# Node mixing layers, edge aggregation and top-1 expert feed-forward

A Trainium2 kernel in Tile, and a series of changes to it. Each change is traced through the code, then its result is given.

The kernel keeps 6250 node rows in `X` and works through them in 13 groups of up to 512 rows, with four layers of attention by a 256-wide context and a GELU feed-forward. Between these steps `edges()` loads edge rows, sums rows of equal source with a matmul and scatter-adds them into four DRAM tables, in 208 batches. A graph layer and a router follow; the last stage then gathers 128 rows for each of 80 expert slots, applies that expert and scatters the rows to `out`. `tc.manual_schedule()` leaves each engine's instructions in code order, and semaphores come from the recorded reads and writes of each tile. A tile takes one of its tag's slots at its first write and gives it back after its last reader; PSUM is split into six `mm` banks and two `seg` banks.

## The inputs

The reference program's inputs, by name, type and shape:

~~~text
x: float32 [6250, 256]
src: int32 [106250]
dst: int32 [106250]
edge_attr_64: float32 [106250, 64]
L0_gnn_u: float32 [64, 128]
L0_gnn_W1: float32 [448, 512]
L0_gnn_b1: float32 [512]
L0_gnn_W2: float32 [512, 256]
L0_gnn_b2: float32 [256]
L0_mix_Wq: float32 [4, 256, 256]
L0_mix_Wk: float32 [4, 256, 256]
L0_mix_Wv: float32 [4, 256, 256]
L0_mix_Wo: float32 [4, 256, 256]
L0_mix_bo: float32 [4, 256]
L0_mix_ln1_g: float32 [4, 256]
L0_mix_ln1_b: float32 [4, 256]
L0_mix_W1: float32 [4, 256, 1024]
L0_mix_b1: float32 [4, 1024]
L0_mix_W2: float32 [4, 1024, 256]
L0_mix_b2: float32 [4, 256]
L0_mix_ln2_g: float32 [4, 256]
L0_mix_ln2_b: float32 [4, 256]
L0_ffn_router_w: float32 [32, 256]
L0_ffn_router_b: float32 [32]
L0_ffn_W1: float32 [32, 256, 64]
L0_ffn_b1: float32 [32, 64]
L0_ffn_W2: float32 [32, 64, 256]
L0_ffn_b2: float32 [32, 256]
~~~

## The kernel

This version passes the check below.

~~~python
from contextlib import ExitStack
import numpy as np
import concourse.bass as bass
import concourse.tile as tile
from concourse import mybir
from concourse._compat import with_exitstack
from concourse.masks import make_identity
F32 = mybir.dt.float32
I32 = mybir.dt.int32
U32 = mybir.dt.uint32
AF = mybir.ActivationFunctionType
ALU = mybir.AluOpType
AX = mybir.AxisListType
PSUM = bass.MemoryType.PSUM
DRAM = bass.MemoryType.DRAM
P = 128
N = 6250
D = 256
E = 106250
DE = 64
NT = (N + P - 1) // P
NG = (N + 511) // 512
HEADS, DH = 8, 32
DEPTH = 4
FF = 1024
NHB = FF // P
GH = 512
NX = 32
XH = 64
EPS = 1e-5
QK_SCALE = DH ** -0.25
ET = (E + P - 1) // P
EB = 4
NEB = (ET + EB - 1) // EB
CB = 2
NTAB = 4
TROWS = 6400
TDUMP = NT * P
SLOTS = N // P + NX
XROWS = NT * P
C_G1, C_B1, C_G2, C_B2 = 0, 8, 16, 24
C_F1 = 32
C_GB = 64
C_U = 68
NCOL = 69
@with_exitstack
def graph_layer_kernel(ctx, tc, x, src, edge, cols, rows, rwt, gw1, gw2, wq, wk, wv, wo, w1, w2, xw1, xw2, out):
    nc = tc.nc
    ctx.enter_context(tc.manual_schedule())
    dram = ctx.enter_context(tc.tile_pool(name="dram", bufs=1, space=DRAM))
    const = ctx.enter_context(tc.tile_pool(name="const", bufs=1))
    psum = ctx.enter_context(tc.tile_pool(name="psum", bufs=6, space=PSUM))
    def bank(dtype=F32):
        return psum.tile([P, 512], dtype, name="mm")
    def bank2():
        return psum.tile([P, 2, 512], F32, name="seg", bufs=2)
    ident = const.tile([P, P], F32, name="ident")
    make_identity(nc, ident)
    eps = const.tile([P, 1], F32, name="eps")
    nc.vector.memset(eps, EPS)
    col = const.tile([P, NCOL], F32, name="col")
    nc.sync.dma_start(out=col, in_=cols)
    expert = const.tile([P, NT], F32, name="expert")
    rank = const.tile([P, NT], F32, name="rank")
    run = const.tile([P, NX], F32, name="run")
    tabs = [dram.tile([TROWS, DE + 1], F32, name=f"tab{i}") for i in range(NTAB)]
    x1d = dram.tile([XROWS, D], F32, name="x1d")
    def group(g):
        i0 = 4 * g
        n = min(4, NT - i0)
        r = min(P, N - i0 * P)
        return i0, n, r, i0 * P, min(512, N - i0 * P)
    def pairs(n):
        return [(j, min(2, n - j)) for j in range(0, n, 2)]
    def row_bcast(pool, i0, n, name):
        t = pool.tile([P, n], F32, name=name)
        nc.sync.dma_start(out=t, in_=rows[:, i0:i0 + n].to_broadcast([P, n]))
        return t
    def node_rows(t, i0, n, r):
        return t[i0 * P:i0 * P + (n - 1) * P + r, :].rearrange("(j p) d -> p j d", p=r)
    def layernorm(small, n, r, source, dest):
        st = small.tile([P, 4, 6], F32, name="st")
        mv = small.tile([P, 4, 2], F32, name="mv")
        sd = small.tile([P, 4], F32, name="sd")
        rs = small.tile([P, 4], F32, name="rs")
        for j in range(n):
            nc.vector.bn_stats(out=st[:r, j, :], in_=source(j))
            nc.vector.bn_aggr(out=mv[:r, j, :], in_=st[:r, j, :])
        nc.scalar.activation(sd[:r, :n], mv[:r, :n, 1], AF.Sqrt, bias=eps[:r], scale=1.0)
        nc.vector.reciprocal(rs[:r, :n], sd[:r, :n])
        for j in range(n):
            nc.vector.tensor_scalar(out=dest(j), in0=source(j), scalar1=mv[:r, j, 0:1], scalar2=rs[:r, j:j + 1],
                                    op0=ALU.subtract, op1=ALU.mult)
    def transposed(hT, z, n, r, cnt, gcol=None, bcol=None):
        for k in range(2):
            ps = bank()
            for j in range(n):
                nc.tensor.transpose(ps[:, j * P:j * P + r], z[j][:r, k * P:(k + 1) * P], ident[:r, :r])
            if gcol is None:
                nc.scalar.copy(hT[:, k, :cnt], ps[:, :cnt])
            else:
                nc.scalar.activation(hT[:, k, :cnt], ps[:, :cnt], AF.Identity,
                                     bias=col[:, bcol + k:bcol + k + 1], scale=col[:, gcol + k:gcol + k + 1])
    with ExitStack() as body:
        small = body.enter_context(tc.tile_pool(name="small", bufs=3))
        state = body.enter_context(tc.tile_pool(name="state", bufs=1))
        wff = body.enter_context(tc.tile_pool(name="wff", bufs=1))
        ffp = body.enter_context(tc.tile_pool(name="ffp", bufs=1))
        X = state.tile([P, NT, D], F32, name="X")
        qT = state.tile([P, 2, N], F32, name="qT")
        M = state.tile([P, 2, D], F32, name="M")
        FFW, BO, B2 = {}, {}, {}
        def load_w1(l):
            FFW["w1", l] = wff.tile([P, 2, FF], F32, name="w1")
            nc.sync.dma_start(out=FFW["w1", l], in_=w1[l].rearrange("(k p) f -> p k f", p=P))
        def load_w2(l):
            FFW["w2", l] = wff.tile([P, NHB, D], F32, name="w2")
            nc.sync.dma_start(out=FFW["w2", l], in_=w2[l].rearrange("(k p) c -> p k c", p=P))
            B2[l] = row_bcast(wff, (DEPTH + l) * D, D, "b2")
        def load_wo(l):
            FFW["wo", l] = wff.tile([P, 2, D], F32, name="wo")
            nc.sync.dma_start(out=FFW["wo", l], in_=wo[l].rearrange("(k p) c -> p k c", p=P))
        def load_bo(l):
            BO[l] = row_bcast(wff, l * D, D, "bo")
        Z2, HT2 = {}, {}
        def attn_out(l, g):
            i0, n, r, t0, cnt = group(g)
            for j0, m in pairs(n):
                ps = bank().rearrange("p (j d) -> p j d", j=2)
                for j in range(m):
                    c0 = t0 + (j0 + j) * P
                    for k in range(2):
                        nc.tensor.matmul(ps[:r, j, :], qT[:, k, c0:c0 + r], M[:, k, :], start=(k == 0), stop=(k == 1))
                xs = X[:r, i0 + j0:i0 + j0 + m, :]
                nc.vector.tensor_tensor(out=xs, in0=ps[:r, :m, :], in1=xs, op=ALU.add)
                nc.vector.tensor_tensor(out=xs, in0=xs, in1=BO[l][:r].unsqueeze(1).to_broadcast([r, m, D]), op=ALU.add)
            z = [ffp.tile([P, D], F32, name="z2", bufs=4) for _ in range(n)]
            layernorm(small, n, r, lambda j: X[:r, i0 + j, :], lambda j: z[j][:r])
            Z2[g] = z
        def attn_out_t(l, g):
            i0, n, r, t0, cnt = group(g)
            HT2[g] = ffp.tile([P, 2, 512], F32, name="hT2")
            transposed(HT2[g], Z2.pop(g), n, r, cnt, C_G2 + 2 * l, C_B2 + 2 * l)
        HID = {}
        def ff_in(l, g):
            i0, n, r, t0, cnt = group(g)
            h, w = HT2.pop(g), FFW["w1", l]
            HID[g] = []
            for b in range(NHB):
                ps = bank()
                for k in range(2):
                    nc.tensor.matmul(ps[:, :cnt], w[:, k, b * P:(b + 1) * P], h[:, k, :cnt], start=(k == 0), stop=(k == 1))
                hid = ffp.tile([P, 512], F32, name="hid", bufs=NHB)
                c = C_F1 + l * NHB + b
                nc.scalar.activation(hid[:, :cnt], ps[:, :cnt], AF.Gelu, bias=col[:, c:c + 1], scale=1.0)
                HID[g].append(hid)
        def ff_out(l, g):
            i0, n, r, t0, cnt = group(g)
            hid, w = HID.pop(g), FFW["w2", l]
            for j0, m in pairs(n):
                ps = bank().rearrange("p (j d) -> p j d", j=2)
                for j in range(m):
                    c0 = (j0 + j) * P
                    for b in range(NHB):
                        nc.tensor.matmul(ps[:r, j, :], hid[b][:, c0:c0 + r], w[:, b, :], start=(b == 0), stop=(b == NHB - 1))
                xs = X[:r, i0 + j0:i0 + j0 + m, :]
                nc.vector.tensor_tensor(out=xs, in0=ps[:r, :m, :], in1=xs, op=ALU.add)
                nc.vector.tensor_tensor(out=xs, in0=xs, in1=B2[l][:r].unsqueeze(1).to_broadcast([r, m, D]), op=ALU.add)
        with ExitStack() as mix:
            wqp = mix.enter_context(tc.tile_pool(name="wqp", bufs=1))
            ap = mix.enter_context(tc.tile_pool(name="ap", bufs=1))
            ep = mix.enter_context(tc.tile_pool(name="ep", bufs=2))
            for g in range(NG):
                i0, n, r, t0, cnt = group(g)
                nc.sync.dma_start(out=X[:r, i0:i0 + n, :], in_=node_rows(x, i0, n, r))
                if g == 0:
                    WQ = {}
                    def load_wqkv(l):
                        t = wqp.tile([P, 2, 3 * D], F32, name="wqkv")
                        for i, w in enumerate((wq, wv, wk)):
                            nc.sync.dma_start(out=t[:, :, i * D:(i + 1) * D], in_=w[l].rearrange("(k p) c -> p k c", p=P))
                        WQ[l] = t
                    load_wqkv(0)
            srci = ep.tile([P, ET], I32, name="srci", bufs=1)
            srcf = ep.tile([P, ET], F32, name="srcf", bufs=1)
            nc.sync.dma_start(out=srci, in_=src)
            nc.vector.tensor_copy(srcf, srci)
            dumpi = ep.tile([P, 1], I32, name="dumpi", bufs=1)
            dump = ep.tile([P, 1], F32, name="dump", bufs=1)
            nc.gpsimd.iota(dumpi, pattern=[[0, 1]], base=TDUMP, channel_multiplier=1)
            nc.vector.tensor_copy(dump, dumpi)
            earlier = ep.tile([P, P], F32, name="earlier", bufs=1)
            nc.gpsimd.memset(earlier, 1.0)
            nc.gpsimd.affine_select(out=earlier, in_=earlier, compare_op=ALU.is_gt, fill=0.0, base=0,
                                    pattern=[[-1, P]], channel_multiplier=1)
            zero = ep.tile([P, 10 * (DE + 1)], F32, name="zero", bufs=1)
            nc.vector.memset(zero, 0.0)
            for t in tabs:
                tv = t.rearrange("(q p r) c -> q p (r c)", q=TROWS // (P * 10), p=P)
                for q in range(TROWS // (P * 10)):
                    nc.sync.dma_start(out=tv[q], in_=zero)
            nc.sync.dma_start(out=x1d[N:XROWS, :], in_=zero[:XROWS - N, :D])
            EDGE, EQ = {}, {}
            steps = {"load": 0, "match": 0, "add": 0}
            def edge_load():
                b = steps["load"]
                if b >= NEB:
                    return
                t0 = b * EB
                m = min(CB * EB, ET - t0)
                t = ep.tile([P, CB * EB, DE + 1], F32, name="edge", bufs=3)
                nc.sync.dma_start(out=t[:, :m, :DE], in_=edge[:, t0:t0 + m, :])
                nc.vector.memset(t[:, :m, DE:], 1.0)
                for i in range(CB):
                    EDGE[b + i] = t[:, i * EB:(i + 1) * EB, :]
                steps["load"] = b + CB
            def edge_match():
                b = steps["match"]
                if b >= NEB:
                    return
                steps["match"] += 1
                t0 = b * EB
                m = min(EB, ET - t0)
                idx = srcf[:, t0:t0 + m]
                ps = psum.tile([P, EB, P], F32, name="seg", bufs=2)
                for i in range(m):
                    nc.tensor.transpose(ps[:, i, :], srcf[:, t0 + i:t0 + i + 1].to_broadcast([P, P]), ident)
                eq = ep.tile([P, EB, P], F32, name="eq")
                nc.vector.tensor_tensor(out=eq[:, :m], in0=ps[:, :m], in1=idx.unsqueeze(2).to_broadcast([P, m, P]),
                                        op=ALU.is_equal)
                again = ep.tile([P, EB, P], F32, name="again", bufs=1)
                nc.vector.tensor_tensor(out=again[:, :m], in0=eq[:, :m], in1=earlier.unsqueeze(1).to_broadcast([P, m, P]),
                                        op=ALU.mult)
                a = ep.tile([P, EB], F32, name="a")
                nc.vector.tensor_reduce(out=a[:, :m], in_=again[:, :m], axis=AX.X, op=ALU.max)
                nc.vector.scalar_tensor_tensor(out=a[:, :m], in0=idx, scalar=dump, in1=a[:, :m],
                                               op0=ALU.subtract, op1=ALU.mult)
                row = ep.tile([P, EB], I32, name="row", bufs=4)
                nc.vector.tensor_tensor(out=row[:, :m], in0=idx, in1=a[:, :m], op=ALU.subtract)
                EQ[b] = (eq, row, m)
            def edge_add():
                b = steps["add"]
                if b >= steps["match"]:
                    return
                steps["add"] += 1
                eq, row, m = EQ.pop(b)
                e = EDGE.pop(b)
                ps = psum.tile([P, EB, DE + 1], F32, name="seg", bufs=2)
                for i in range(m):
                    nc.tensor.matmul(ps[:, i, :], eq[:, i, :], e[:, i, :], start=True, stop=True)
                s = ep.tile([P, EB, DE + 1], F32, name="s", bufs=4)
                nc.scalar.copy(s[:, :m], ps[:, :m])
                for i in range(m):
                    nc.gpsimd.indirect_dma_start(
                        out=tabs[i], out_offset=bass.IndirectOffsetOnAxis(ap=row[:, i:i + 1], axis=0),
                        in_=s[:, i, :], in_offset=None, compute_op=ALU.add)
            def edges():
                edge_add()
                if steps["match"] + CB >= steps["load"]:
                    edge_load()
                edge_match()
            edge_load()
            edge_load()
            Z1, HT1, KVQ = {}, {}, {}
            ctxt = {}
            def norm1(g):
                i0, n, r, t0, cnt = group(g)
                z = [ap.tile([P, D], F32, name="z1", bufs=4) for _ in range(n)]
                layernorm(small, n, r, lambda j: X[:r, i0 + j, :], lambda j: z[j][:r])
                Z1[g] = z
            def norm1_t(l, g):
                i0, n, r, t0, cnt = group(g)
                HT1[g] = ap.tile([P, 2, 512], F32, name="hT1")
                transposed(HT1[g], Z1.pop(g), n, r, cnt, C_G1 + 2 * l, C_B1 + 2 * l)
            def qkv(l, g):
                i0, n, r, t0, cnt = group(g)
                h, w = HT1.pop(g), WQ[l]
                kps = []
                gm = small.tile([P, 2], F32, name="gm")
                for b in range(2):
                    ps = bank()
                    for k in range(2):
                        c = 2 * D + b * P
                        nc.tensor.matmul(ps[:, :cnt], w[:, k, c:c + P], h[:, k, :cnt], start=(k == 0), stop=(k == 1))
                    nc.vector.tensor_reduce(out=gm[:, b:b + 1], in_=ps[:, :cnt], axis=AX.X, op=ALU.max)
                    kps.append(ps)
                alpha = None
                if g:
                    mx = small.tile([P, 2], F32, name="mx")
                    nc.vector.tensor_tensor(out=mx, in0=gm, in1=ctxt["m"], op=ALU.max)
                    alpha = small.tile([P, 2], F32, name="alpha")
                    nc.vector.tensor_tensor(out=alpha, in0=ctxt["m"], in1=mx, op=ALU.subtract)
                    nc.scalar.activation(alpha, alpha, AF.Exp, scale=QK_SCALE)
                else:
                    mx = gm
                ctxt["m"] = mx
                nb = small.tile([P, 2], F32, name="nb")
                nc.vector.tensor_scalar(out=nb, in0=mx, scalar1=-QK_SCALE, scalar2=None, op0=ALU.mult)
                ks = small.tile([P, 2], F32, name="ks")
                ek = []
                for b in range(2):
                    t = ap.tile([P, 512], F32, name="ek", bufs=2)
                    nc.scalar.activation(t[:, :cnt], kps[b][:, :cnt], AF.Exp, bias=nb[:, b:b + 1], scale=QK_SCALE,
                                         accum_out=ks[:, b:b + 1])
                    ek.append(t)
                if g:
                    nc.vector.tensor_tensor(out=ctxt["l"], in0=ctxt["l"], in1=alpha, op=ALU.mult)
                    nc.vector.tensor_tensor(out=ctxt["l"], in0=ctxt["l"], in1=ks, op=ALU.add)
                else:
                    ctxt["l"] = small.tile([P, 2], F32, name="l", bufs=2)
                    nc.vector.tensor_copy(ctxt["l"], ks)
                qs, vs = [], []
                for j in range(n):
                    ps = bank()
                    for k in range(2):
                        nc.tensor.matmul(ps[:r], h[:, k, j * P:j * P + r], w[:, k, :2 * D], start=(k == 0), stop=(k == 1))
                    v = ap.tile([P, D], F32, name="v", bufs=4)
                    nc.scalar.copy(v[:r], ps[:r, D:])
                    q = ap.tile([P, HEADS, DH], F32, name="q", bufs=4)
                    qp = ps[:r, :D].rearrange("p (h d) -> p h d", h=HEADS)
                    qm = small.tile([P, HEADS], F32, name="qm")
                    nc.vector.tensor_reduce(out=qm[:r], in_=qp, axis=AX.X, op=ALU.max)
                    nc.vector.tensor_tensor(out=q[:r], in0=qp, in1=qm[:r].unsqueeze(2).to_broadcast([r, HEADS, DH]),
                                            op=ALU.subtract)
                    nc.scalar.activation(q[:r], q[:r], AF.Exp, scale=QK_SCALE)
                    qs.append(q)
                    vs.append(v)
                for j in range(n):
                    q = qs[j]
                    sm = small.tile([P, HEADS], F32, name="sm")
                    nc.vector.tensor_reduce(out=sm[:r], in_=q[:r], axis=AX.X, op=ALU.add)
                    nc.vector.reciprocal(sm[:r], sm[:r])
                    nc.vector.tensor_tensor(out=q[:r], in0=q[:r], in1=sm[:r].unsqueeze(2).to_broadcast([r, HEADS, DH]),
                                            op=ALU.mult)
                KVQ[g] = (ek, vs, qs, alpha)
            def context(g):
                i0, n, r, t0, cnt = group(g)
                ek, vs, qs, alpha = KVQ.pop(g)
                kt = []
                for b in range(2):
                    ps = bank()
                    for j in range(n):
                        nc.tensor.transpose(ps[:r, j * P:(j + 1) * P], ek[b][:, j * P:j * P + r], ident)
                    t = ap.tile([P, 512], F32, name="kt", bufs=2)
                    nc.vector.tensor_copy(t[:r, :n * P], ps[:r, :n * P])
                    kt.append(t)
                for k in range(2):
                    ps = bank()
                    for j in range(n):
                        q = qs[j].rearrange("p h d -> p (h d)")
                        nc.tensor.transpose(ps[:, j * P:j * P + r], q[:r, k * P:(k + 1) * P], ident[:r, :r])
                    nc.scalar.copy(qT[:, k, t0:t0 + cnt], ps[:, :cnt])
                ps = bank()[:, :D].rearrange("p (b c) -> p b c", b=2)
                for b in range(2):
                    for j in range(n):
                        nc.tensor.matmul(ps[:, b, :], kt[b][:r, j * P:(j + 1) * P], vs[j][:r, b * P:(b + 1) * P],
                                         start=(j == 0), stop=(j == n - 1))
                if g == 0:
                    ctxt["C"] = ap.tile([P, 2, P], F32, name="C")
                    nc.vector.tensor_copy(ctxt["C"], ps)
                else:
                    for b in range(2):
                        nc.vector.scalar_tensor_tensor(out=ctxt["C"][:, b], in0=ctxt["C"][:, b], scalar=alpha[:, b:b + 1],
                                                       in1=ps[:, b], op0=ALU.mult, op1=ALU.add)
            heads = ap.tile([P, P], F32, name="heads")
            nc.vector.memset(heads, 0.0)
            for h in range(P // DH):
                nc.vector.memset(heads[h * DH:(h + 1) * DH, h * DH:(h + 1) * DH], 1.0)
            def context_out(l):
                rl = small.tile([P, 2], F32, name="rl")
                nc.vector.reciprocal(rl, ctxt["l"])
                C = ctxt["C"]
                ps = bank()
                for b in range(2):
                    nc.vector.scalar_tensor_tensor(out=C[:, b], in0=C[:, b], scalar=rl[:, b:b + 1], in1=heads,
                                                   op0=ALU.mult, op1=ALU.mult)
                    nc.tensor.transpose(ps[:, b * P:(b + 1) * P], C[:, b], ident)
                CT = ap.tile([P, 2, P], F32, name="CT")
                nc.vector.tensor_copy(CT, ps[:, :2 * P].rearrange("p (b c) -> p b c", b=2))
                ps = bank().rearrange("p (b c) -> p b c", b=2)
                for b in range(2):
                    nc.tensor.matmul(ps[:, b], CT[:, b], FFW["wo", l][:, b, :], start=True, stop=True)
                nc.vector.tensor_copy(M, ps)
            def start(g):
                i0, n, r, t0, cnt = group(g)
                layernorm(small, n, r, lambda j: X[:r, i0 + j, :], lambda j: X[:r, i0 + j, :])
                norm1(g)
            start(0)
            load_wo(0)
            load_bo(0)
            load_w1(0)
            load_w2(0)
            for g in range(NG):
                norm1_t(0, g)
                if g + 1 < NG:
                    start(g + 1)
                if g:
                    context(g - 1)
                qkv(0, g)
                edges()
            context(NG - 1)
            for l in range(DEPTH - 1):
                context_out(l)
                load_wqkv(l + 1)
                attn_out(l, 0)
                attn_out_t(l, 0)
                load_wo(l + 1)
                attn_out(l, 1)
                for g in range(NG):
                    ff_in(l, g)
                    edges()
                    if g + 1 < NG:
                        attn_out_t(l, g + 1)
                    else:
                        load_w1(l + 1)
                    ff_out(l, g)
                    norm1(g)
                    edges()
                    if g:
                        context(g - 1)
                    edges()
                    if g + 2 < NG:
                        attn_out(l, g + 2)
                    elif g + 2 == NG:
                        load_bo(l + 1)
                    norm1_t(l + 1, g)
                    edges()
                    qkv(l + 1, g)
                    edges()
                load_w2(l + 1)
                context(NG - 1)
            while steps["add"] < NEB:
                edges()
            l = DEPTH - 1
            context_out(l)
        with ExitStack() as gs:
            gw = gs.enter_context(tc.tile_pool(name="gw", bufs=1))
            gp = gs.enter_context(tc.tile_pool(name="gp", bufs=1))
            gwx = gw.tile([P, 2, GH], F32, name="gwx")
            gwe = gw.tile([DE, GH], F32, name="gwe")
            gwu = gw.tile([P, GH], F32, name="gwu")
            gwo = gw.tile([P, GH // P, D], F32, name="gwo")
            nc.sync.dma_start(out=gwx, in_=gw1[0:D, :].rearrange("(k p) h -> p k h", p=P))
            nc.sync.dma_start(out=gwe, in_=gw1[D:D + DE, :])
            nc.sync.dma_start(out=gwu, in_=gw1[D + DE:, :])
            nc.sync.dma_start(out=gwo, in_=gw2.rearrange("(k p) c -> p k c", p=P))
            gb2 = row_bcast(gw, 2 * DEPTH * D, D, "gb2")
            rb = row_bcast(gw, (2 * DEPTH + 1) * D, NX, "rb")
            rw = gw.tile([P, 2, NX], F32, name="rw")
            nc.sync.dma_start(out=rw, in_=rwt.rearrange("(k p) e -> p k e", p=P))
            gb1 = gw.tile([P, GH // P], F32, name="gb1")
            ps = bank()
            for b in range(GH // P):
                nc.tensor.matmul(ps[:, b:b + 1], gwu[:, b * P:(b + 1) * P], col[:, C_U:C_U + 1], start=True, stop=True)
            nc.vector.tensor_tensor(out=gb1, in0=ps[:, :GH // P], in1=col[:, C_GB:C_GB + GH // P], op=ALU.add)
            experts = gw.tile([P, NX], F32, name="experts")
            nc.gpsimd.iota(experts, pattern=[[1, NX]], base=0, channel_multiplier=0, allow_small_or_imprecise_dtypes=True)
            before = gw.tile([P, P], F32, name="before")
            nc.gpsimd.memset(before, 1.0)
            nc.gpsimd.affine_select(out=before, in_=before, compare_op=ALU.is_gt, fill=0.0, base=0,
                                    pattern=[[1, P]], channel_multiplier=-1)
            ones = gw.tile([P, P], F32, name="ones")
            nc.vector.memset(ones, 1.0)
            nc.vector.memset(run, 0.0)
            nc.vector.memset(rank, 0.0)
            nc.vector.memset(expert, -1.0)
            XT, ZX, AGG, GHID, Z3 = {}, {}, {}, {}, {}
            def graph_load(g):
                i0, n, r, t0, cnt = group(g)
                xt = gp.tile([P, 4, D], F32, name="xt", bufs=2)
                nc.sync.dma_start(out=xt[:r, :n, :], in_=node_rows(x, i0, n, r))
                tb = gp.tile([P, NTAB, 4, DE + 1], F32, name="tb")
                for i in range(NTAB):
                    nc.sync.dma_start(out=tb[:r, i, :n, :], in_=node_rows(tabs[i], i0, n, r))
                XT[g] = (xt, tb)
            def graph_in(g):
                i0, n, r, t0, cnt = group(g)
                xt, tb = XT[g]
                zx = [gp.tile([P, D], F32, name="zx", bufs=4) for _ in range(n)]
                layernorm(small, n, r, lambda j: xt[:r, j, :], lambda j: zx[j][:r])
                nc.vector.tensor_tensor(out=tb[:r, 0:2, :n], in0=tb[:r, 0:2, :n], in1=tb[:r, 2:4, :n], op=ALU.add)
                nc.vector.tensor_tensor(out=tb[:r, 0, :n], in0=tb[:r, 0, :n], in1=tb[:r, 1, :n], op=ALU.add)
                rc = small.tile([P, 4], F32, name="rc")
                nc.vector.tensor_scalar(out=rc[:r, :n], in0=tb[:r, 0, :n, DE], scalar1=1.0, scalar2=None, op0=ALU.max)
                nc.vector.reciprocal(rc[:r, :n], rc[:r, :n])
                ag = gp.tile([P, 4, DE], F32, name="ag")
                nc.vector.tensor_tensor(out=ag[:r, :n], in0=tb[:r, 0, :n, :DE],
                                        in1=rc[:r, :n].unsqueeze(2).to_broadcast([r, n, DE]), op=ALU.mult)
                ZX[g], AGG[g] = zx, ag
            def graph_hidden(g):
                i0, n, r, t0, cnt = group(g)
                xT = gp.tile([P, 2, 512], F32, name="xT")
                transposed(xT, ZX.pop(g), n, r, cnt)
                ag = AGG.pop(g)
                ps = bank()
                for j in range(n):
                    nc.tensor.transpose(ps[:DE, j * P:j * P + r], ag[:r, j, :], ident[:r, :r])
                aT = gp.tile([DE, 512], F32, name="aT")
                nc.vector.tensor_copy(aT[:, :cnt], ps[:DE, :cnt])
                GHID[g] = []
                for b in range(GH // P):
                    ps = bank()
                    for k in range(2):
                        nc.tensor.matmul(ps[:, :cnt], gwx[:, k, b * P:(b + 1) * P], xT[:, k, :cnt], start=(k == 0), stop=False)
                    nc.tensor.matmul(ps[:, :cnt], gwe[:, b * P:(b + 1) * P], aT[:, :cnt], start=False, stop=True)
                    h = gp.tile([P, 512], F32, name="gh", bufs=GH // P)
                    nc.scalar.activation(h[:, :cnt], ps[:, :cnt], AF.Relu, bias=gb1[:, b:b + 1], scale=1.0)
                    GHID[g].append(h)
            def graph_out(g):
                i0, n, r, t0, cnt = group(g)
                xt, _ = XT.pop(g)
                h = GHID.pop(g)
                for j0, m in pairs(n):
                    ps = bank().rearrange("p (j d) -> p j d", j=2)
                    for j in range(m):
                        c0 = (j0 + j) * P
                        for b in range(GH // P):
                            nc.tensor.matmul(ps[:r, j, :], h[b][:, c0:c0 + r], gwo[:, b, :], start=(b == 0), stop=(b == GH // P - 1))
                    xs = X[:r, i0 + j0:i0 + j0 + m, :]
                    nc.vector.tensor_tensor(out=xs, in0=ps[:r, :m, :], in1=xs, op=ALU.add)
                    nc.vector.tensor_tensor(out=xs, in0=xs, in1=gb2[:r].unsqueeze(1).to_broadcast([r, m, D]), op=ALU.add)
                    nc.vector.tensor_tensor(out=xs, in0=xs, in1=xt[:r, j0:j0 + m, :], op=ALU.add)
                nc.sync.dma_start(out=node_rows(x1d, i0, n, r), in_=X[:r, i0:i0 + n, :])
                z = [gp.tile([P, D], F32, name="z3", bufs=4) for _ in range(n)]
                layernorm(small, n, r, lambda j: X[:r, i0 + j, :], lambda j: z[j][:r])
                Z3[g] = z
            def route(g):
                i0, n, r, t0, cnt = group(g)
                z = Z3.pop(g)
                zT = gp.tile([P, 2, 512], F32, name="zT")
                transposed(zT, z, n, r, cnt)
                for j in range(n):
                    i = i0 + j
                    ps = bank()
                    for k in range(2):
                        nc.tensor.matmul(ps[:r, :NX], zT[:, k, j * P:j * P + r], rw[:, k, :], start=(k == 0), stop=(k == 1))
                    lg = gp.tile([P, NX], F32, name="lg", bufs=2)
                    nc.vector.tensor_tensor(out=lg[:r], in0=ps[:r, :NX], in1=rb[:r], op=ALU.add)
                    top = small.tile([P, 8], F32, name="top")
                    at = small.tile([P, 8], U32, name="at")
                    ef = expert[:r, i:i + 1]
                    nc.vector.max(out=top[:r], in_=lg[:r])
                    nc.vector.max_index(out=at[:r], in_max=top[:r], in_values=lg[:r])
                    nc.vector.tensor_copy(ef, at[:r, 0:1])
                    oh = gp.tile([P, NX], F32, name="oh", bufs=2)[:r]
                    nc.vector.tensor_scalar(out=oh, in0=experts[:r], scalar1=ef, scalar2=None, op0=ALU.is_equal)
                    ps = bank()
                    nc.tensor.matmul(ps[:r, :NX], before[:r, :r], oh, start=True, stop=True)
                    nc.tensor.matmul(ps[:, NX:2 * NX], ones[:r, :], oh, start=True, stop=True)
                    rk = gp.tile([P, NX], F32, name="rk", bufs=2)
                    nc.vector.tensor_tensor(out=rk[:r], in0=ps[:r, :NX], in1=run[:r], op=ALU.add)
                    nc.vector.tensor_tensor(out=rk[:r], in0=rk[:r], in1=oh, op=ALU.mult)
                    nc.vector.tensor_reduce(out=rank[:r, i:i + 1], in_=rk[:r], axis=AX.X, op=ALU.add)
                    nc.vector.tensor_tensor(out=run, in0=ps[:, NX:2 * NX], in1=run, op=ALU.add)
            attn_out(l, 0)
            attn_out_t(l, 0)
            graph_load(0)
            attn_out(l, 1)
            for g in range(NG):
                ff_in(l, g)
                graph_in(g)
                if g + 1 < NG:
                    attn_out_t(l, g + 1)
                if g:
                    graph_out(g - 1)
                if g + 1 < NG:
                    graph_load(g + 1)
                ff_out(l, g)
                if g + 2 < NG:
                    attn_out(l, g + 2)
                graph_hidden(g)
                if g:
                    route(g - 1)
            graph_out(NG - 1)
            route(NG - 1)
    small = ctx.enter_context(tc.tile_pool(name="small2", bufs=3))
    mp = ctx.enter_context(tc.tile_pool(name="mp", bufs=1))
    ld = ctx.enter_context(tc.tile_pool(name="ld", bufs=8))
    lanes = mp.tile([P, P], F32, name="lanes")
    nc.gpsimd.iota(lanes, pattern=[[1, P]], base=0, channel_multiplier=0, allow_small_or_imprecise_dtypes=True)
    tokv = mp.tile([P, NT], F32, name="tokv")
    nc.gpsimd.iota(tokv, pattern=[[P, NT]], base=-N, channel_multiplier=1, allow_small_or_imprecise_dtypes=True)
    cnt_i = mp.tile([P, NX], I32, name="cnt_i")
    nc.vector.tensor_scalar(out=cnt_i, in0=run, scalar1=float(P - 1), scalar2=None, op0=ALU.add)
    nc.vector.tensor_scalar(out=cnt_i, in0=cnt_i, scalar1=7, scalar2=None, op0=ALU.arith_shift_right)
    tiles = mp.tile([P, NX], F32, name="tiles")
    nc.vector.tensor_copy(tiles, cnt_i)
    ends = mp.tile([P, NX], F32, name="ends")
    one_row = mp.tile([P, NX], F32, name="one_row")
    nc.vector.memset(one_row, 1.0)
    nc.vector.tensor_tensor_scan(out=ends, data0=one_row, data1=tiles, initial=0.0, op0=ALU.mult, op1=ALU.add)
    offs = mp.tile([P, NX], F32, name="offs")
    nc.vector.tensor_tensor(out=offs, in0=ends, in1=tiles, op=ALU.subtract)
    nc.vector.tensor_scalar(out=offs, in0=offs, scalar1=float(P), scalar2=None, op0=ALU.mult)
    ge = mp.tile([P, SLOTS, NX], F32, name="ge")
    nc.vector.tensor_tensor(out=ge, in0=ends.unsqueeze(1).to_broadcast([P, SLOTS, NX]),
                            in1=lanes[:, :SLOTS].unsqueeze(2).to_broadcast([P, SLOTS, NX]), op=ALU.is_le)
    et = mp.tile([P, SLOTS], F32, name="et")
    nc.vector.tensor_reduce(out=et, in_=ge, axis=AX.X, op=ALU.add)
    ei = mp.tile([P, SLOTS], I32, name="ei")
    nc.vector.tensor_scalar(out=ei, in0=et, scalar1=float(NX - 1), scalar2=None, op0=ALU.min)
    onehot = mp.tile([P, NT, NX], F32, name="onehot")
    nc.vector.tensor_tensor(out=onehot, in0=lanes[:, :NX].unsqueeze(1).to_broadcast([P, NT, NX]),
                            in1=expert.unsqueeze(2).to_broadcast([P, NT, NX]), op=ALU.is_equal)
    nc.vector.tensor_tensor(out=onehot, in0=onehot, in1=offs.unsqueeze(1).to_broadcast([P, NT, NX]), op=ALU.mult)
    pos = mp.tile([P, NT], F32, name="pos")
    nc.vector.tensor_reduce(out=pos, in_=onehot, axis=AX.X, op=ALU.add)
    posi = mp.tile([P, NT], I32, name="posi")
    nc.vector.tensor_tensor(out=posi, in0=pos, in1=rank, op=ALU.add)
    hi_i = mp.tile([P, NT], I32, name="hi_i")
    lo_i = mp.tile([P, NT], I32, name="lo_i")
    nc.vector.tensor_scalar(out=hi_i, in0=posi, scalar1=7, scalar2=None, op0=ALU.arith_shift_right)
    nc.vector.tensor_scalar(out=lo_i, in0=posi, scalar1=P - 1, scalar2=None, op0=ALU.bitwise_and)
    hi = mp.tile([P, NT], F32, name="hi")
    lo = mp.tile([P, NT], F32, name="lo")
    nc.vector.tensor_copy(hi, hi_i)
    nc.vector.tensor_copy(lo, lo_i)
    sps = bank()
    for i in range(NT):
        r = min(P, N - i * P)
        a = small.tile([P, P], F32, name="a")
        b = small.tile([P, SLOTS], F32, name="b")
        nc.vector.tensor_scalar(out=a[:r], in0=lanes[:r], scalar1=lo[:r, i:i + 1], scalar2=None, op0=ALU.is_equal)
        nc.vector.tensor_scalar(out=b[:r], in0=lanes[:r, :SLOTS], scalar1=hi[:r, i:i + 1], scalar2=tokv[:r, i:i + 1],
                                op0=ALU.is_equal, op1=ALU.mult)
        nc.tensor.matmul(sps[:, :SLOTS], a[:r], b[:r], start=(i == 0), stop=(i == NT - 1))
    tok = mp.tile([P, SLOTS], I32, name="tok")
    nc.vector.tensor_scalar(out=tok, in0=sps[:, :SLOTS], scalar1=float(N), scalar2=None, op0=ALU.add)
    hbuf = [mp.tile([XH + 1, P], F32, name=f"xh{i}") for i in range(3)]
    for t in hbuf:
        nc.vector.memset(t[XH:, :], 1.0)
    G, ZT, HX = {}, {}, {}
    def expert_load(s):
        xg = ld.tile([P, D], F32, name="xg")
        nc.gpsimd.indirect_dma_start(out=xg, out_offset=None, in_=x1d,
                                     in_offset=bass.IndirectOffsetOnAxis(ap=tok[:, s:s + 1], axis=0))
        e = nc.sync.value_load(ei[0:1, s:s + 1], min_val=0, max_val=NX - 1)
        wa = ld.tile([P, 2, XH], F32, name="wa")
        nc.sync.dma_start(out=wa, in_=xw1[bass.ds(e, 1), :, :].rearrange("o (p k) h -> p (o k) h", k=2))
        wb = ld.tile([XH + 1, D + 1], F32, name="wb")
        nc.sync.dma_start(out=wb, in_=xw2[bass.ds(e, 1), :, :].rearrange("o h c -> (o h) c"))
        G[s] = (xg, wa, wb)
    def expert_norm(s):
        xg = G[s][0]
        ZT[s] = z = ld.tile([P, D], F32, name="z")
        layernorm(small, 1, P, lambda j: xg, lambda j: z)
    def expert_norm_t(s):
        zv = ZT[s].rearrange("p (c k) -> p c k", k=2)
        ps = bank()
        for k in range(2):
            nc.tensor.transpose(ps[:, k * P:(k + 1) * P], zv[:, :, k], ident)
        ZT[s] = zT = ld.tile([P, 2, P], F32, name="zT")
        nc.scalar.copy(zT, ps[:, :2 * P].rearrange("p (k c) -> p k c", k=2))
    def expert_hidden(s):
        xg, wa, wb = G[s]
        zT = ZT.pop(s)
        ps = bank()
        for k in range(2):
            nc.tensor.matmul(ps[:XH, :P], wa[:, k, :], zT[:, k, :], start=(k == 0), stop=(k == 1))
        h = hbuf[s % 3]
        nc.scalar.activation(h[:XH, :], ps[:XH, :P], AF.Relu, bias=wb[:XH, D:D + 1], scale=1.0)
        HX[s] = h
    def expert_out(s):
        xg, wa, wb = G.pop(s)
        h = HX.pop(s)
        ps = bank()
        nc.tensor.matmul(ps[:, :D], h, wb[:, :D], start=True, stop=True)
        o = ld.tile([P, D], F32, name="o")
        nc.vector.scalar_tensor_tensor(out=o, in0=ps[:, :D], scalar=0.0, in1=xg, op0=ALU.max, op1=ALU.add)
        st = nc.gpsimd.indirect_dma_start(out=out, out_offset=bass.IndirectOffsetOnAxis(ap=tok[:, s:s + 1], axis=0),
                                          in_=o, in_offset=None, bounds_check=N - 1, oob_is_err=False)
        tc.declare_no_dep(st.ins, group="out", reason="rows of other nodes")
        tc.add_to_no_dep_group("out", st.ins)
    ahead = 4
    for s in range(ahead):
        expert_load(s)
    for s in range(SLOTS + 3):
        if s + ahead < SLOTS:
            expert_load(s + ahead)
        if s >= 3:
            expert_out(s - 3)
        if 2 <= s < SLOTS + 2:
            expert_hidden(s - 2)
        if 1 <= s < SLOTS + 1:
            expert_norm_t(s - 1)
        if s < SLOTS:
            expert_norm(s)
def _laid_out(i):
    src = np.concatenate([i["src"], np.full(P * ET - E, N, i["src"].dtype)]).reshape(P, ET)
    edge = i["edge_attr_64"]
    edge = np.concatenate([edge, np.zeros((P * ET - E, DE), edge.dtype)]).reshape(P, ET, DE)
    def cols(a):
        return np.asarray(a).reshape(-1, P).T
    col = np.concatenate([cols(i[f"L0_mix_{n}"]) for n in ("ln1_g", "ln1_b", "ln2_g", "ln2_b", "b1")]
                         + [cols(i["L0_gnn_b1"]), cols(i["L0_gnn_u"][0])], axis=1)
    row = np.concatenate([np.asarray(i[n]).reshape(-1)
                          for n in ("L0_mix_bo", "L0_mix_b2", "L0_gnn_b2", "L0_ffn_router_b")])[None]
    b1 = np.asarray(i["L0_ffn_b1"])
    xw2 = np.concatenate([i["L0_ffn_W2"], i["L0_ffn_b2"][:, None, :]], axis=1)
    xw2 = np.concatenate([xw2, np.concatenate([b1, np.zeros((NX, 1), b1.dtype)], axis=1)[:, :, None]], axis=2)
    return {
        "x": i["x"], "src": src, "edge": edge, "cols": col, "rows": row, "rwt": np.asarray(i["L0_ffn_router_w"]).T,
        "gw1": i["L0_gnn_W1"], "gw2": i["L0_gnn_W2"], "wq": i["L0_mix_Wq"], "wk": i["L0_mix_Wk"], "wv": i["L0_mix_Wv"],
        "wo": i["L0_mix_Wo"], "w1": i["L0_mix_W1"], "w2": i["L0_mix_W2"], "xw1": i["L0_ffn_W1"], "xw2": xw2,
    }
def kernel(**inputs):
    import concourse.bacc as bacc
    from concourse.bass_utils import run_bass_kernel_spmd
    nc = bacc.Bacc("TRN2", target_bir_lowering=False, num_devices=1)
    arrays, args = {}, []
    for name, a in _laid_out(inputs).items():
        a = np.ascontiguousarray(a)
        arrays[f"in_{name}"] = a
        args.append(nc.dram_tensor(f"in_{name}", a.shape, mybir.dt.from_np(a.dtype), kind="ExternalInput").ap())
    args.append(nc.dram_tensor("out_x", (N, D), F32, kind="ExternalOutput").ap())
    with tile.TileContext(nc) as tc:
        graph_layer_kernel(tc, *args)
    r = run_bass_kernel_spmd(nc, [arrays], core_ids=[0])
    return r.results[0]["out_x"]
~~~

## The check

Each version is built for the chip and then run in the instruction-level simulator with its race detector on. The run must end, and the outputs must be finite and agree with the reference within bounds. A version can fail by a data race (a PSUM bank conflict among them), a semaphore race, a deadlock, NaN or inf, wrong values, a read of memory that it has not written, or a refusal by the build. The simulator fills memory that was never written with NaN and refuses most reads of bytes that still belong to an earlier tile. Tile gives a tile its slot at its first write; tiles of one tag take their slots in the order in which the code first writes them, while other ready work may be reordered; a deadlock over slots is found when the kernel is built.

## Change 1, to the kernel above

~~~diff
--- before.py
+++ after.py
@@ -60,7 +60,7 @@
     nc.vector.memset(eps, EPS)
     col = const.tile([P, NCOL], F32, name="col")
     nc.sync.dma_start(out=col, in_=cols)
-    expert = const.tile([P, NT], F32, name="expert")
+    onehot = const.tile([P, NT, NX], F32, name="onehot")
     rank = const.tile([P, NT], F32, name="rank")
     run = const.tile([P, NX], F32, name="run")
     tabs = [dram.tile([TROWS, DE + 1], F32, name=f"tab{i}") for i in range(NTAB)]
@@ -120,7 +120,6 @@
         def load_wo(l):
             FFW["wo", l] = wff.tile([P, 2, D], F32, name="wo")
             nc.sync.dma_start(out=FFW["wo", l], in_=wo[l].rearrange("(k p) c -> p k c", p=P))
-        def load_bo(l):
             BO[l] = row_bcast(wff, l * D, D, "bo")
         Z2, HT2 = {}, {}
         def attn_out(l, g):
@@ -387,17 +386,16 @@
                 norm1(g)
             start(0)
             load_wo(0)
-            load_bo(0)
             load_w1(0)
             load_w2(0)
             for g in range(NG):
                 norm1_t(0, g)
                 if g + 1 < NG:
                     start(g + 1)
+                qkv(0, g)
+                edges()
                 if g:
                     context(g - 1)
-                qkv(0, g)
-                edges()
             context(NG - 1)
             for l in range(DEPTH - 1):
                 context_out(l)
@@ -421,8 +419,6 @@
                     edges()
                     if g + 2 < NG:
                         attn_out(l, g + 2)
-                    elif g + 2 == NG:
-                        load_bo(l + 1)
                     norm1_t(l + 1, g)
                     edges()
                     qkv(l + 1, g)
@@ -463,7 +459,7 @@
             nc.vector.memset(ones, 1.0)
             nc.vector.memset(run, 0.0)
             nc.vector.memset(rank, 0.0)
-            nc.vector.memset(expert, -1.0)
+            nc.vector.memset(onehot, 0.0)
             XT, ZX, AGG, GHID, Z3 = {}, {}, {}, {}, {}
             def graph_load(g):
                 i0, n, r, t0, cnt = group(g)
@@ -538,12 +534,12 @@
                     nc.vector.tensor_tensor(out=lg[:r], in0=ps[:r, :NX], in1=rb[:r], op=ALU.add)
                     top = small.tile([P, 8], F32, name="top")
                     at = small.tile([P, 8], U32, name="at")
-                    ef = expert[:r, i:i + 1]
+                    ef = small.tile([P, 1], F32, name="ef")
                     nc.vector.max(out=top[:r], in_=lg[:r])
                     nc.vector.max_index(out=at[:r], in_max=top[:r], in_values=lg[:r])
-                    nc.vector.tensor_copy(ef, at[:r, 0:1])
-                    oh = gp.tile([P, NX], F32, name="oh", bufs=2)[:r]
-                    nc.vector.tensor_scalar(out=oh, in0=experts[:r], scalar1=ef, scalar2=None, op0=ALU.is_equal)
+                    nc.vector.tensor_copy(ef[:r], at[:r, 0:1])
+                    oh = onehot[:r, i, :]
+                    nc.vector.tensor_scalar(out=oh, in0=experts[:r], scalar1=ef[:r], scalar2=None, op0=ALU.is_equal)
                     ps = bank()
                     nc.tensor.matmul(ps[:r, :NX], before[:r, :r], oh, start=True, stop=True)
                     nc.tensor.matmul(ps[:, NX:2 * NX], ones[:r, :], oh, start=True, stop=True)
@@ -575,7 +571,7 @@
             route(NG - 1)
     small = ctx.enter_context(tc.tile_pool(name="small2", bufs=3))
     mp = ctx.enter_context(tc.tile_pool(name="mp", bufs=1))
-    ld = ctx.enter_context(tc.tile_pool(name="ld", bufs=8))
+    ld = ctx.enter_context(tc.tile_pool(name="ld", bufs=4))
     lanes = mp.tile([P, P], F32, name="lanes")
     nc.gpsimd.iota(lanes, pattern=[[1, P]], base=0, channel_multiplier=0, allow_small_or_imprecise_dtypes=True)
     tokv = mp.tile([P, NT], F32, name="tokv")
@@ -599,9 +595,6 @@
     nc.vector.tensor_reduce(out=et, in_=ge, axis=AX.X, op=ALU.add)
     ei = mp.tile([P, SLOTS], I32, name="ei")
     nc.vector.tensor_scalar(out=ei, in0=et, scalar1=float(NX - 1), scalar2=None, op0=ALU.min)
-    onehot = mp.tile([P, NT, NX], F32, name="onehot")
-    nc.vector.tensor_tensor(out=onehot, in0=lanes[:, :NX].unsqueeze(1).to_broadcast([P, NT, NX]),
-                            in1=expert.unsqueeze(2).to_broadcast([P, NT, NX]), op=ALU.is_equal)
     nc.vector.tensor_tensor(out=onehot, in0=onehot, in1=offs.unsqueeze(1).to_broadcast([P, NT, NX]), op=ALU.mult)
     pos = mp.tile([P, NT], F32, name="pos")
     nc.vector.tensor_reduce(out=pos, in_=onehot, axis=AX.X, op=ALU.add)
@@ -631,7 +624,7 @@
         nc.vector.memset(t[XH:, :], 1.0)
     G, ZT, HX = {}, {}, {}
     def expert_load(s):
-        xg = ld.tile([P, D], F32, name="xg")
+        xg = ld.tile([P, D], F32, name="xg", bufs=6)
         nc.gpsimd.indirect_dma_start(out=xg, out_offset=None, in_=x1d,
                                      in_offset=bass.IndirectOffsetOnAxis(ap=tok[:, s:s + 1], axis=0))
         e = nc.sync.value_load(ei[0:1, s:s + 1], min_val=0, max_val=NX - 1)
@@ -642,15 +635,15 @@
         G[s] = (xg, wa, wb)
     def expert_norm(s):
         xg = G[s][0]
-        ZT[s] = z = ld.tile([P, D], F32, name="z")
+        z = ld.tile([P, D], F32, name="z", bufs=3)
         layernorm(small, 1, P, lambda j: xg, lambda j: z)
-    def expert_norm_t(s):
-        zv = ZT[s].rearrange("p (c k) -> p c k", k=2)
         ps = bank()
+        zv = z.rearrange("p (c k) -> p c k", k=2)
         for k in range(2):
             nc.tensor.transpose(ps[:, k * P:(k + 1) * P], zv[:, :, k], ident)
-        ZT[s] = zT = ld.tile([P, 2, P], F32, name="zT")
+        zT = ld.tile([P, 2, P], F32, name="zT", bufs=3)
         nc.scalar.copy(zT, ps[:, :2 * P].rearrange("p (k c) -> p k c", k=2))
+        ZT[s] = zT
     def expert_hidden(s):
         xg, wa, wb = G[s]
         zT = ZT.pop(s)
@@ -671,20 +664,18 @@
                                           in_=o, in_offset=None, bounds_check=N - 1, oob_is_err=False)
         tc.declare_no_dep(st.ins, group="out", reason="rows of other nodes")
         tc.add_to_no_dep_group("out", st.ins)
-    ahead = 4
-    for s in range(ahead):
+    tc.add_to_no_dep_group
+    for s in range(3):
         expert_load(s)
-    for s in range(SLOTS + 3):
-        if s + ahead < SLOTS:
-            expert_load(s + ahead)
-        if s >= 3:
-            expert_out(s - 3)
-        if 2 <= s < SLOTS + 2:
-            expert_hidden(s - 2)
-        if 1 <= s < SLOTS + 1:
-            expert_norm_t(s - 1)
+    for s in range(SLOTS + 2):
+        if s + 3 < SLOTS:
+            expert_load(s + 3)
         if s < SLOTS:
             expert_norm(s)
+        if 1 <= s <= SLOTS:
+            expert_hidden(s - 1)
+        if s >= 2:
+            expert_out(s - 2)
 def _laid_out(i):
     src = np.concatenate([i["src"], np.full(P * ET - E, N, i["src"].dtype)]).reshape(P, ET)
     edge = i["edge_attr_64"]
~~~

The change builds `onehot` during `route`, loads `bo` inside `load_wo`, runs `qkv` before `context` in the first layer's loop, and regroups the expert pipeline over fewer buffers. Two things are to be checked: whether the single `bo` slot is free for layer `l + 1` without blocking remaining `attn_out(l, g)` calls, and whether `ek`, `v` and `q` have slots while `context(g - 1)` is pending.

`load_wo(l + 1)`, now with the `bo` load, stands before `attn_out(l, 1)`; the one slot is read until `attn_out(l, 12)`. Edge loads queue behind it on `nc.sync`, and their `edge_add` matmuls precede `attn_out(l, 3)`: a circle. `qkv(0, 1)` fills all six `mm` banks while group 0 holds both `ek`, four `v` and four `q` slots until `context(0)`, which needs a bank: another circle.

Slots are handed out on leaving `tile.TileContext(nc)`. Pools are placed earlier, while `graph_layer_kernel` runs, so their size is met first.

`onehot` puts 49 × 32 × 4 = 6,272 bytes per partition into `const`, where `expert` took 224. With rows padded to 32 bytes, `const` holds 7,456, `small` 1,792, `state` 102,240, `wff` 20,480, `ffp` 24,576, `wqp` 6,144 and `ap` 27,136: 189,824 in all. The Trainium skill, "SBUF — State Buffer", gives about 208 KiB usable, 212,992 bytes, so about 23,000 remain. `ep`, open beside all of these, needs 26,656, and the build cannot place it.

Verdict: the build refuses it.

Result: the version was refused by the build.

~~~text
ValueError: Not enough space for pool "ep" with 26.03125 kb per partition, max_allocated=0 in MemoryType.SB. There was 22.46875 kb per partition left
  Pool allocated at kernel.py:171
  line 708, in kernel: graph_layer_kernel(tc, *args)
~~~

## Change 2, to the kernel above

~~~diff
--- before.py
+++ after.py
@@ -120,7 +120,6 @@
         def load_wo(l):
             FFW["wo", l] = wff.tile([P, 2, D], F32, name="wo")
             nc.sync.dma_start(out=FFW["wo", l], in_=wo[l].rearrange("(k p) c -> p k c", p=P))
-        def load_bo(l):
             BO[l] = row_bcast(wff, l * D, D, "bo")
         Z2, HT2 = {}, {}
         def attn_out(l, g):
@@ -387,17 +386,16 @@
                 norm1(g)
             start(0)
             load_wo(0)
-            load_bo(0)
             load_w1(0)
             load_w2(0)
             for g in range(NG):
                 norm1_t(0, g)
                 if g + 1 < NG:
                     start(g + 1)
+                qkv(0, g)
+                edges()
                 if g:
                     context(g - 1)
-                qkv(0, g)
-                edges()
             context(NG - 1)
             for l in range(DEPTH - 1):
                 context_out(l)
@@ -421,8 +419,6 @@
                     edges()
                     if g + 2 < NG:
                         attn_out(l, g + 2)
-                    elif g + 2 == NG:
-                        load_bo(l + 1)
                     norm1_t(l + 1, g)
                     edges()
                     qkv(l + 1, g)
@@ -575,7 +571,7 @@
             route(NG - 1)
     small = ctx.enter_context(tc.tile_pool(name="small2", bufs=3))
     mp = ctx.enter_context(tc.tile_pool(name="mp", bufs=1))
-    ld = ctx.enter_context(tc.tile_pool(name="ld", bufs=8))
+    ld = ctx.enter_context(tc.tile_pool(name="ld", bufs=4))
     lanes = mp.tile([P, P], F32, name="lanes")
     nc.gpsimd.iota(lanes, pattern=[[1, P]], base=0, channel_multiplier=0, allow_small_or_imprecise_dtypes=True)
     tokv = mp.tile([P, NT], F32, name="tokv")
@@ -631,7 +627,7 @@
         nc.vector.memset(t[XH:, :], 1.0)
     G, ZT, HX = {}, {}, {}
     def expert_load(s):
-        xg = ld.tile([P, D], F32, name="xg")
+        xg = ld.tile([P, D], F32, name="xg", bufs=6)
         nc.gpsimd.indirect_dma_start(out=xg, out_offset=None, in_=x1d,
                                      in_offset=bass.IndirectOffsetOnAxis(ap=tok[:, s:s + 1], axis=0))
         e = nc.sync.value_load(ei[0:1, s:s + 1], min_val=0, max_val=NX - 1)
@@ -642,15 +638,15 @@
         G[s] = (xg, wa, wb)
     def expert_norm(s):
         xg = G[s][0]
-        ZT[s] = z = ld.tile([P, D], F32, name="z")
+        z = ld.tile([P, D], F32, name="z", bufs=3)
         layernorm(small, 1, P, lambda j: xg, lambda j: z)
-    def expert_norm_t(s):
-        zv = ZT[s].rearrange("p (c k) -> p c k", k=2)
         ps = bank()
+        zv = z.rearrange("p (c k) -> p c k", k=2)
         for k in range(2):
             nc.tensor.transpose(ps[:, k * P:(k + 1) * P], zv[:, :, k], ident)
-        ZT[s] = zT = ld.tile([P, 2, P], F32, name="zT")
+        zT = ld.tile([P, 2, P], F32, name="zT", bufs=3)
         nc.scalar.copy(zT, ps[:, :2 * P].rearrange("p (k c) -> p k c", k=2))
+        ZT[s] = zT
     def expert_hidden(s):
         xg, wa, wb = G[s]
         zT = ZT.pop(s)
@@ -671,20 +667,18 @@
                                           in_=o, in_offset=None, bounds_check=N - 1, oob_is_err=False)
         tc.declare_no_dep(st.ins, group="out", reason="rows of other nodes")
         tc.add_to_no_dep_group("out", st.ins)
-    ahead = 4
-    for s in range(ahead):
+    tc.add_to_no_dep_group
+    for s in range(3):
         expert_load(s)
-    for s in range(SLOTS + 3):
-        if s + ahead < SLOTS:
-            expert_load(s + ahead)
-        if s >= 3:
-            expert_out(s - 3)
-        if 2 <= s < SLOTS + 2:
-            expert_hidden(s - 2)
-        if 1 <= s < SLOTS + 1:
-            expert_norm_t(s - 1)
+    for s in range(SLOTS + 2):
+        if s + 3 < SLOTS:
+            expert_load(s + 3)
         if s < SLOTS:
             expert_norm(s)
+        if 1 <= s <= SLOTS:
+            expert_hidden(s - 1)
+        if s >= 2:
+            expert_out(s - 2)
 def _laid_out(i):
     src = np.concatenate([i["src"], np.full(P * ET - E, N, i["src"].dtype)]).reshape(P, ET)
     edge = i["edge_attr_64"]
~~~

The change loads `bo` inside `load_wo`, moves `qkv` ahead of `context` in the first layer's loop, and shortens the expert pipeline with smaller pools. Two things are to be checked: whether the two `ek` slots let `qkv(0, g)` write before `context(g - 1)` has read, and whether every `attn_out(l, g)` can read `BO[l]` given where `load_wo(l + 1)` writes the one `bo` slot.

`ek` has two slots, each `qkv` writes two tiles, and the transposes in `context` read them. `qkv(0, 0)` fills both. `qkv(0, 1)` now precedes `context(0)`: its key matmuls take two `mm` banks, its query and value matmuls four, all six. The key banks are freed by the `Exp` into `ek`, which waits for a slot. The other four are freed by writes into `v` and `q`, whose four slots each group 0 holds until `context(0)`. The first transpose of `context(0)` needs a seventh bank. So `ek` waits for `context(0)`, that for `mm`, and `mm` for `ek`. The fourth `edge` tile waits as well: the first is held until batch 1 is added, behind `context(0)`.

`load_wo(l + 1)` writes the one `bo` slot ahead of `attn_out(l, 1)`, while `attn_out(l, 12)` still reads it; edge loads behind it feed `edge_add` matmuls ahead of `attn_out(l, 3)`. That second circle starts after the first layer's loop; the first closes inside it, at `g = 1`.

Verdict: it deadlocks.

Result: the version deadlocked.

~~~text
DeadlockException: Deadlock detected!
Tile edge_1120 (needed by I-1121, InstDMACopy from kernel.py::211) is waiting for a slot of tag 'edge' (without tag= or offset=, a tile's tag is its name) of pool 'ep' (bufs=3); all of that tag's slots are held by edge_157, edge_160, edge_713.
Tile mm_525 (needed by I-526, InstMatmult from kernel.py::342) is waiting for a slot of tag 'mm' (without tag= or offset=, a tile's tag is its name) of pool 'psum' (bufs=6); all of that tag's slots are held by mm_414, mm_418, mm_436, mm_446, mm_456, mm_466.
Tile ek_430 (needed by I-431, InstActivation from kernel.py::302) is waiting for a slot of tag 'ek' (without tag= or offset=, a tile's tag is its name) of pool 'ap' (bufs=2); all of that tag's slots are held by ek_284, ek_286.
[cut]
~~~

## Change 3, to the kernel above

~~~diff
--- before.py
+++ after.py
@@ -421,8 +421,8 @@
                     edges()
                     if g + 2 < NG:
                         attn_out(l, g + 2)
-                    elif g + 2 == NG:
-                        load_bo(l + 1)
+                    else:
+                        load_bo(l + 1) if g + 2 == NG else None
                     norm1_t(l + 1, g)
                     edges()
                     qkv(l + 1, g)
@@ -575,7 +575,7 @@
             route(NG - 1)
     small = ctx.enter_context(tc.tile_pool(name="small2", bufs=3))
     mp = ctx.enter_context(tc.tile_pool(name="mp", bufs=1))
-    ld = ctx.enter_context(tc.tile_pool(name="ld", bufs=8))
+    ld = ctx.enter_context(tc.tile_pool(name="ld", bufs=4))
     lanes = mp.tile([P, P], F32, name="lanes")
     nc.gpsimd.iota(lanes, pattern=[[1, P]], base=0, channel_multiplier=0, allow_small_or_imprecise_dtypes=True)
     tokv = mp.tile([P, NT], F32, name="tokv")
@@ -631,7 +631,7 @@
         nc.vector.memset(t[XH:, :], 1.0)
     G, ZT, HX = {}, {}, {}
     def expert_load(s):
-        xg = ld.tile([P, D], F32, name="xg")
+        xg = ld.tile([P, D], F32, name="xg", bufs=6)
         nc.gpsimd.indirect_dma_start(out=xg, out_offset=None, in_=x1d,
                                      in_offset=bass.IndirectOffsetOnAxis(ap=tok[:, s:s + 1], axis=0))
         e = nc.sync.value_load(ei[0:1, s:s + 1], min_val=0, max_val=NX - 1)
@@ -642,15 +642,15 @@
         G[s] = (xg, wa, wb)
     def expert_norm(s):
         xg = G[s][0]
-        ZT[s] = z = ld.tile([P, D], F32, name="z")
+        z = ld.tile([P, D], F32, name="z", bufs=3)
         layernorm(small, 1, P, lambda j: xg, lambda j: z)
-    def expert_norm_t(s):
-        zv = ZT[s].rearrange("p (c k) -> p c k", k=2)
         ps = bank()
+        zv = z.rearrange("p (c k) -> p c k", k=2)
         for k in range(2):
             nc.tensor.transpose(ps[:, k * P:(k + 1) * P], zv[:, :, k], ident)
-        ZT[s] = zT = ld.tile([P, 2, P], F32, name="zT")
+        zT = ld.tile([P, 2, P], F32, name="zT", bufs=3)
         nc.scalar.copy(zT, ps[:, :2 * P].rearrange("p (k c) -> p k c", k=2))
+        ZT[s] = zT
     def expert_hidden(s):
         xg, wa, wb = G[s]
         zT = ZT.pop(s)
@@ -671,20 +671,18 @@
                                           in_=o, in_offset=None, bounds_check=N - 1, oob_is_err=False)
         tc.declare_no_dep(st.ins, group="out", reason="rows of other nodes")
         tc.add_to_no_dep_group("out", st.ins)
-    ahead = 4
-    for s in range(ahead):
+    tc.add_to_no_dep_group
+    for s in range(3):
         expert_load(s)
-    for s in range(SLOTS + 3):
-        if s + ahead < SLOTS:
-            expert_load(s + ahead)
-        if s >= 3:
-            expert_out(s - 3)
-        if 2 <= s < SLOTS + 2:
-            expert_hidden(s - 2)
-        if 1 <= s < SLOTS + 1:
-            expert_norm_t(s - 1)
+    for s in range(SLOTS + 2):
+        if s + 3 < SLOTS:
+            expert_load(s + 3)
         if s < SLOTS:
             expert_norm(s)
+        if 1 <= s <= SLOTS:
+            expert_hidden(s - 1)
+        if s >= 2:
+            expert_out(s - 2)
 def _laid_out(i):
     src = np.concatenate([i["src"], np.full(P * ET - E, N, i["src"].dtype)]).reshape(P, ET)
     edge = i["edge_attr_64"]
~~~

The change rewrites the `load_bo` branch in another form, merges `expert_norm_t` into `expert_norm`, shortens the expert pipeline by a stage, and cuts the `ld` buffers. Two things are to be checked: whether four slots of `wa` and `wb` let `expert_load(s + 3)` wait for `expert_out(s - 1)` without a cycle, and whether `hbuf[s % 3]` is read by `expert_out` before `expert_hidden` rewrites it.

`ld` gives `wa` and `wb` four slots, and iteration `s` issues `expert_load(s + 3)`, whose tiles follow those of `s - 1`. `expert_hidden(s - 1)` reads that `wa` last, in iteration `s`; `expert_out(s - 1)` reads that `wb` last, in iteration `s + 1`. The waiting DMAs on `nc.sync` hold back only weight loads of `s + 3` and later. Up to that `expert_out`, the work uses `xg` through `s + 1` and weights through `s`, all requested by iteration `s - 2`. On `nc.gpsimd` the gather for `s + 3` takes the `xg` slot of `s - 3`, whose last reader stands in iteration `s - 1`. No wait closes on itself.

`expert_hidden(s)` writes `hbuf[s % 3]` in iteration `s + 1`, and the matmul of `expert_out(s)` reads it in iteration `s + 2`. The next writer is `expert_hidden(s + 3)` in iteration `s + 4`, and the recorded read makes it wait. It writes `h[:XH, :]`, 64 rows, so the row of ones stays. The rewritten branch calls `load_bo(l + 1)` at `g = 11` only.

Verdict: it passes the check.

Result: the version passed the check.

## Change 4, on top of change 3

This one passes the check and is taken as given; later changes start from it.

~~~diff
--- before.py
+++ after.py
@@ -631,7 +631,7 @@
         nc.vector.memset(t[XH:, :], 1.0)
     G, ZT, HX = {}, {}, {}
     def expert_load(s):
-        xg = ld.tile([P, D], F32, name="xg", bufs=6)
+        xg = ld.tile([P, D], F32, name="xg")
         nc.gpsimd.indirect_dma_start(out=xg, out_offset=None, in_=x1d,
                                      in_offset=bass.IndirectOffsetOnAxis(ap=tok[:, s:s + 1], axis=0))
         e = nc.sync.value_load(ei[0:1, s:s + 1], min_val=0, max_val=NX - 1)
~~~

## Change 5, on top of change 4

~~~diff
--- before.py
+++ after.py
@@ -421,8 +421,8 @@
                     edges()
                     if g + 2 < NG:
                         attn_out(l, g + 2)
-                    else:
-                        load_bo(l + 1) if g + 2 == NG else None
+                    elif g + 2 == NG:
+                        load_bo(l + 1)
                     norm1_t(l + 1, g)
                     edges()
                     qkv(l + 1, g)
@@ -575,7 +575,7 @@
             route(NG - 1)
     small = ctx.enter_context(tc.tile_pool(name="small2", bufs=3))
     mp = ctx.enter_context(tc.tile_pool(name="mp", bufs=1))
-    ld = ctx.enter_context(tc.tile_pool(name="ld", bufs=4))
+    ld = ctx.enter_context(tc.tile_pool(name="ld", bufs=8))
     lanes = mp.tile([P, P], F32, name="lanes")
     nc.gpsimd.iota(lanes, pattern=[[1, P]], base=0, channel_multiplier=0, allow_small_or_imprecise_dtypes=True)
     tokv = mp.tile([P, NT], F32, name="tokv")
~~~

The change restores the `elif` around `load_bo` and raises the `ld` pool's default from four buffers to eight, which `xg`, `wa`, `wb` and `o` take. Two things are to be checked: whether the enlarged `ld` pool fits in SBUF beside `const`, `small2` and `mp`, and whether the three slots of `z` and `zT` cover the span from `expert_norm` to `expert_hidden`.

Eight buffers apply to `xg`, `wa`, `wb` and `o`. With rows padded to 32 bytes, these take 8 × 1,024, 8 × 512, 8 × 1,056 and 8 × 1,024 bytes per partition; `z` and `zT` add 3,072 each, so `ld` holds 35,072. `mp` holds 21,728, of which `ge` is 10,240 and `onehot` 6,272; `small2` holds 3,072 and `const` 1,408. The sum is 61,280. `X`, `qT` and the weight pools lie in the `body` stack, which closes before `small2` opens. The Trainium skill, "SBUF — State Buffer", gives about 208 KiB usable, so the pool fits.

`expert_norm(s)` writes `z` and transposes it in the same call, so its slot is free well before `expert_norm(s + 3)` takes it. `zT` is written in iteration `s` and read by the matmuls of `expert_hidden(s)` in iteration `s + 1`. The copy that takes its slot belongs to iteration `s + 3`. Two `zT` tiles are live at once, against three slots. The `elif` calls `load_bo(l + 1)` at `g = 11`, after `attn_out(l, 12)` was issued at `g = 10`.

Verdict: it passes the check.

Result: the version passed the check.
